# A change to a kernel

A Trainium2 kernel in raw Bass. Each change is traced through the code before it is run; then its result is given, and at the end why.

## The inputs

From the reference program:

~~~python
kernel_name = 'mk_flamingo_gated_d1_seqx_r8_0825c8'
~~~

The reference program's inputs, by name, type and shape:

~~~text
x: float32 [16, 64, 256]
ctx_1024: float32 [16, 64, 128]
g_xattn: float32 [1]
g_ffn: float32 [1]
L0_xattn_Wq: float32 [256, 2048]
L0_xattn_Wk: float32 [128, 2048]
L0_xattn_Wv: float32 [128, 2048]
L0_xattn_Wo: float32 [2048, 256]
L0_xattn_gq: float32 [128]
L0_xattn_gk: float32 [128]
L0_ffn_ln1_w: float32 [256]
L0_ffn_ln2_w: float32 [256]
L0_ffn_wq: float32 [256, 2048]
L0_ffn_wk: float32 [256, 2048]
L0_ffn_wv: float32 [256, 2048]
L0_ffn_wo: float32 [2048, 256]
L0_ffn_gate_w: float32 [16, 256]
L0_ffn_eg_w: float32 [16, 176, 256]
L0_ffn_eu_w: float32 [16, 176, 256]
L0_ffn_ed_w: float32 [16, 256, 176]
L0_ffn_sg_w: float32 [352, 256]
L0_ffn_su_w: float32 [352, 256]
L0_ffn_sd_w: float32 [256, 352]
~~~

## The kernel

This version passes the check below. Parts that the changes do not touch are left out, as marked.

~~~python
from contextlib import ExitStack
import concourse.bass as bass
from concourse import mybir
F32 = mybir.dt.float32
F32R = mybir.dt.float32r
ALU = mybir.AluOpType
ACT = mybir.ActivationFunctionType
AX = mybir.AxisListType.X
P = 128
LN_EXP = "natural_log_exp_and_others"
SEQ = 64
HALVES = 2
# ... lines 13 to 21 left out
class Unit:
    def __init__(self, plan, kind, half, offset, j=0):
        self.plan, self.kind, self.half, self.offset, self.j = plan, kind, half, offset, j
        self.count = plan.counts[kind]
        self.i = j * 2 + offset
        before = half * self.count + offset
        self.parity = before % 2
# ... lines 29 to 31 left out
        self.last = self.static and self.i == self.count - 1
        self.very_first = self.first and half == 0
        self.final = self.last and half == HALVES - 1
# ... lines 35 to 47 left out
    def done(self, back=0):
        return self.j * 2 + (self.half * self.count + self.offset + 1 - back)
    def loads(self):
        return self.pair * 16 + 16
    def parts(self, tokens):
        count = 2 if self.final else 1
        return [(slice(p * tokens // count, (p + 1) * tokens // count), self.done() + p) for p in range(count)]
class Pair:
    def __init__(self, plan, kind, half, i):
        self.plan, self.kind, self.half, self.i = plan, kind, half, i
        self.count = plan.counts[kind]
        self.n = half * self.count + i + 1
        self.first, self.last = i == 0, i == self.count - 1
# ... lines 61 to 79 left out
        kind, half = self.stages[stage_number]
# ... lines 81 to 85 left out
    def piece(self, u, slot=0):
# ... lines 87 to 102 left out
def plan_of(heads, chunks, shared_chunks):
# ... lines 104 to 113 left out
    beside_pairs("a", 1, ("y", 0), stats=(1, 2), rough=(1, 1), refine=(2, 2), norm=(3, 2), sums=(4, 0), root=(4, 1),
                 scale=(5, 2), turn=(6, 0))
# ... lines 116 to 124 left out
def flamingo_layer(nc, x, ctx_t, ctx, head_a, head_b, pair_v, chunk_m, small, out, shared_units):
    TOK, D = x.shape
# ... lines 127 to 129 left out
    E = 16
# ... lines 131 to 134 left out
    HT = TOK // HALVES
    NT = HT // P
    KD = D // P
# ... lines 138 to 142 left out
    GROUP = 32
# ... lines 144 to 150 left out
    PAIR = 2 * P
    MG, MU = 0, D
    M1, M2 = 2 * D, D
    SM_GQ, SM_GK, SM_LN1, SM_LN2, SM_GX, SM_GF, SM_GATE = 0, 1, 2, 4, 6, 7, 8
# ... lines 155 to 157 left out
    SM_W = SM_TIE + E * E
    with ExitStack() as stack:
# ... lines 160 to 165 left out
        sm = sb("sm", [P, SM_W])
# ... lines 167 to 171 left out
        xt = sb("xt", [P, KD, HT])
# ... lines 173 to 191 left out
        wk_hi, wk_lo = halves_of("wk", [P, D])
# ... lines 193 to 210 left out
        gs, gu = ln_k[:].rearrange("p g k -> p (g k)"), r_k[:].rearrange("p g k -> p (g k)")
        hh = raw_a[:, 0:HT]
# ... lines 213 to 227 left out
        bank_s, bank_t, bank_p = psum("bank_s"), psum("bank_t"), psum("bank_p")
        ld_small, ld_rest, ld_ctx, ld_gates = sem("ld_small"), sem("ld_rest"), sem("ld_ctx"), sem("ld_gates")
        ld_ctxt = [sem(f"ld_ctxt{h}") for h in range(HALVES)]
        ld_x = [[sem(f"ld_x{h}_{t}") for t in range(NT)] for h in range(HALVES)]
# ... lines 232 to 238 left out
        st_out = sem("st_out")
        def stage_sems(tag, names):
            return {n: sem(f"{tag}_{n}") for n in names.split()}
        A = stage_sems("a", "wq_hi wq_lo wk_hi wk_lo q_done k_done sq_q sq_k qt kt scores raw scaled max "
                       "sub exp sum inv norm attn_t vo_done vo_hi vo_lo ssk_done ssq_done ssq ln_q qt_1 "
                       "ln_k r_k r_q pv_done pv_hi pv_lo wo_done")
        B = stage_sems("b", "wq_hi wq_lo wk_hi wk_lo wv_hi wv_lo wo_hi wo_lo q_done k_done v_done qt kt vs scores scaled "
                       "max sub exp sum inv norm t_done attn_t pv_done pv_hi pv_lo wo_done")
        M = stage_sems("m", "wg_hi wg_lo wu_hi wu_lo wd_hi wd_lo g_done u_done silu weighted hh hh_hi hh_lo down")
# ... lines 248 to 255 left out
        xt_ready, xt_hi_ready, xt_lo_ready = sem("xt_ready"), sem("xt_hi_ready"), sem("xt_lo_ready")
        logits_sub, logits_exp = sem("logits_sub"), sem("logits_exp")
        unit_w_ready = sem("unit_w_ready")
# ... lines 259 to 262 left out
        down_part, wo_part = sem("down_part"), sem("wo_part")
        out_ready = sem("out_ready")
# ... lines 265 to 270 left out
        stages = {"a": A, "b": B, "m": M}
        plan = plan_of(H, CH, SHARED)
        STAGES = plan.stages
        PREP = {(step, half): n for n, (step, half) in enumerate((s_, h_) for s_ in "xyt" for h_ in range(HALVES))}
        piece_at, run_units = plan.piece, plan.run
        def turn_banks(u):
            return (bank_t, bank_p) if u.kind == "a" else (bank_p, bank_s if u.kind == "b" else bank_t)
# ... lines 278 to 281 left out
        def value_bank(h):
            return (bank_p, bank_t)[h]
        def context_bank(u, j):
            return (bank_k, bank_p, bank_t, bank_v if u.deferred else bank_s)[j]
        def context_of(u, j):
            return context_bank(u, j)[:, 0:HT // 2].rearrange("p (h n q) -> p h n q", h=2, q=SEQ)
# ... lines 288 to 291 left out
        def key_sums_turned(u):
            return u.n > 1 and plan.piece(u.prev())[0] == "turn"
        def key_sums(u):
            return (bank_v if key_sums_turned(u) else bank_p)[:, 0:HT // 2]
        def by_feature(half, k):
            return own[half][:].rearrange("p t (k n) -> p t k n", k=KD)[:, :, k, :]
        def gate_bank(u):
# ... lines 299 to 304 stand in the diff
        @block.sync
        def _(sp):
            def load_a1(u, h):
                sp.dma_start(raw_a1[h], head_a[2 * u.i + h, :, 0:A1]).then_inc(ld_a1[h], 16)
            def load_a2(u, h):
                sp.dma_start(raw_a2[h][:], head_a[2 * u.i + h, :, A1:A1 + A2]).then_inc(ld_a2[h], 16)
            def load_b1(u, h):
                sp.dma_start(raw_b1[h][:], head_b[2 * u.i + h, :, 0:B1]).then_inc(ld_b1[h], 16)
            def load_b2(u, h):
                sp.dma_start(raw_b2[h][:], head_b[2 * u.i + h, :, B1:B1 + B2]).then_inc(ld_b2[h], 16)
            def load_v(u):
                sp.dma_start(raw_v[:], pair_v[u.i]).then_inc(ld_v, 16)
            def load_m1(u):
                sp.dma_start(raw_m1[u.parity][:], chunk_m[bass.ds(u.i, 1), :, 0:M1].rearrange("h p n -> p (h n)")).then_inc(ld_m1[u.parity], 16)
            def load_m2(u):
                sp.dma_start(raw_m2[u.parity][:], chunk_m[bass.ds(u.i, 1), :, M1:M1 + M2].rearrange("h p n -> p (h n)")).then_inc(ld_m2[u.parity], 16)
            def load_x(half, tiles_of=range(NT)):
                for t in tiles_of:
                    sp.dma_start(xs[:, half, t], x_v[half, :, t]).then_inc(ld_x[half][t], 16)
            sp.dma_start(gates[:], small[:, SM_GX:SM_GF + 1]).then_inc(ld_gates, 16)
# ... lines 325 to 329 left out
            for h in range(2):
                load_a1(a0, h)
                if not h:
                    sp.dma_start(ctxt[:, 0:HT], ctx_t[:, 0:HT]).then_inc(ld_ctxt[0], 16)
            for h in range(2):
                load_a2(a0, h)
            sp.dma_start(sm[:, SM_MASK:SM_W], small[:, SM_MASK:SM_W]).then_inc(ld_rest, 16)
            sp.dma_start(ctx_sb[:], ctx).then_inc(ld_ctx, 16)
            def reload_a1(n):
                for h in range(2):
                    sp.wait_ge(A["wq_lo"], numbered("a", n - 1).of(h))
                    sp.wait_ge(A["wk_lo"], numbered("a", n - 1).of(h))
                    load_a1(numbered("a", n), h)
            reload_a1(1)
            sp.dma_start(ctxt[:, HT:TOK], ctx_t[:, HT:TOK]).then_inc(ld_ctxt[1], 16)
# ... lines 345 to 352 left out
            for n in range(1, HALVES * PAIRS):
                if n < PAIRS:
                    sp.wait_ge(A["vo_done"], n)
                    for h in range(2):
                        load_a2(numbered("a", n), h)
                if n + 2 < HALVES * PAIRS:
                    reload_a1(n + 2)
            def reload_b1(n):
                for h in range(2):
                    sp.wait_ge(B["wq_lo"], numbered("b", n - 1).of(h))
                    sp.wait_ge(B["wk_lo"], numbered("b", n - 1).of(h))
                    load_b1(numbered("b", n), h)
            reload_b1(1)
            for n in range(1, HALVES * PAIRS):
                sp.wait_ge(B["wv_lo"], n)
                load_v(numbered("b", n))
                if n + 1 < HALVES * PAIRS:
                    reload_b1(n + 1)
                for h in range(2):
                    sp.wait_ge(B["wo_lo"], numbered("b", n - 1).of(h))
                    load_b2(numbered("b", n), h)
            def move_own(half, n):
                sp.wait_ge(own_ready, half + 1)
# ... lines 376 to 378 left out
                for a in range(n % 2 * 2, n % 2 * 2 + 2):
                    sp.dma_start(place[m * GROUP:(m + 1) * GROUP, :, a, :],
                                 found[a * GROUP:(a + 1) * GROUP, :, m, :]).then_inc(ld_own, 16)
            def refill(half):
                def unit(u):
                    for load, users in ((load_m1, (M["wg_lo"], M["wu_lo"])), (load_m2, (M["wd_lo"],))):
                        for user in users:
                            sp.wait_ge(user, u.done(2))
                        load(u)
                def units(first, pairs):
                    with sp.Fori(0, pairs) as j:
# ... lines 390 to 395 left out
                for n in range(8):
                    unit(Unit(plan, "m", half, beside + n))
                    move_own(half, n)
                units(beside + 8, (CH - beside) // 2 - 4)
                if (CH - start) % 2:
                    unit(Unit(plan, "m", half, CH - 1))
            for half in range(HALVES):
# ... lines 403 to 412 stand in the diff
                ks = ks or range(chunks)
                n = 3 * ks[0]
                for k in ks:
                    cols = slice(k * P, (k + 1) * P)
                    for w, m in ((w_hi, m_hi), (w_hi, m_lo), (w_lo, m_hi)):
                        last = nc.tensor.matmul(bank[:], w[:, cols], m(k), start=n == 0, stop=n == 3 * chunks - 1)
                        n += 1
                return last
            def tokens_hi(u):
                return lambda k: xt_hi[u.half][:, k, :]
            def tokens_lo(u):
                return lambda k: xt_lo[u.half][:, k, :]
            def await_acc(u, bank):
                if u.stage_number:
                    if u.kind == "m" and u.half:
                        pe.wait_ge(out_ready, bank + 1)
                    else:
                        pe.wait_ge(acc_free, 2 * u.stage_number - 1 + bank)
            def add_output(u, h, w_hi, w_lo, tiles_of=slice(NT)):
                hi, lo = pv_hi[:, h], pv_lo[:, h]
                for t in range(NT)[tiles_of]:
                    tok = slice(t * P, (t + 1) * P)
# ... lines 435 to 437 left out
                    for n, (w, m) in enumerate(((hi, w_hi), (hi, w_lo), (lo, w_hi))):
# ... lines 439 to 451 left out
            def last_outputs(u):
# ... lines 453 to 455 left out
                add_output(u, 1, wo_hi[1][:], wo_lo[1][:], slice(0, NT // 2)).then_inc(wo_part, 1)
                add_output(u, 1, wo_hi[1][:], wo_lo[1][:], slice(NT // 2, NT)).then_inc(B["wo_done"], 1)
            def output_chunk(u):
                pe.wait_ge(M["wd_lo"], u.done())
                w_hi, w_lo = wo_hi[u.parity], wo_lo[u.parity]
                hi, lo = pv_hi[:, u.parity], pv_lo[:, u.parity]
                for k in range(KD):
                    cols = slice(k * P, (k + 1) * P)
                    if u.first:
                        await_acc(u, k)
                    for part, number in u.parts(HT):
                        pe.wait_ge(M["hh_lo"], number)
# ... lines 468 to 474 stand in the diff
                if u.needs_tokens:
                    pe.wait_ge(xt_lo_ready, KD * u.tokens_number)
                if not u.in_first_pair:
                    pe.wait_ge(M["silu"], u.done(2))
                pe.wait_ge(M["wg_lo"], u.done())
                project(gate_bank(u), wq_hi[u.parity], wq_lo[u.parity], tokens_hi(u), tokens_lo(u)).then_inc(M["g_done"], 1)
            def project_up(u, ks=range(KD)):
                if not u.in_first_pair:
                    pe.wait_ge(M["hh"], u.done(2))
# ... lines 484 to 489 stand in the diff
                if u.needs_tokens and not h:
                    pe.wait_ge(xt_lo_ready, KD * u.tokens_number)
                if u.kind == "b" and h:
                    pe.wait_ge(B["qt"], u.of(0))
                pe.wait_ge(stage["wq_lo"], u.of(h))
                project(query_bank(u, h), wq_hi[h], wq_lo[h], tokens_hi(u), tokens_lo(u)).then_inc(stage["q_done"], 1)
            def project_keys(u, h):
                stage, bank = stages[u.kind], key_bank(u, h)
                pe.wait_ge(stage["wk_lo"], u.of(h))
                if h and bank is bank_k and u.kind == "b":
                    pe.wait_ge(B["kt"], u.of(0))
                if h and bank is bank_q:
                    pe.wait_ge(B["qt"], u.of(1))
                if u.kind == "a":
                    if u.needs_tokens and not h:
                        pe.wait_ge(ctxt_lo_ready, u.half + 1)
                    toks = slice(u.half * HT, (u.half + 1) * HT)
                    last = project(bank, wk_hi[h], wk_lo[h], lambda k: ctxt_hi[:, toks], lambda k: ctxt_lo[:, toks], 1)
                else:
                    last = project(bank, wk_hi[h], wk_lo[h], tokens_hi(u), tokens_lo(u))
                last.then_inc(stage["k_done"], 1)
            def project_values(u, second_tiles):
# ... lines 512 to 514 left out
                for b in range(NT // 2):
                    t = b + second_tiles * (NT // 2)
                    n = 0
                    for k in range(KD):
                        x_hi, x_lo = (x[u.half][:, k, t * P:(t + 1) * P] for x in (xt_hi, xt_lo))
                        cols = slice(k * PAIR, (k + 1) * PAIR)
                        for m, w in ((x_hi, wv_hi), (x_hi, wv_lo), (x_lo, wv_hi)):
                            last = nc.tensor.matmul(bank_v[:, b * PAIR:(b + 1) * PAIR], m, w[:, cols],
                                                    start=n == 0, stop=n == 3 * KD - 1)
# ... lines 524 to 532 left out
            def norm_q(u):
# ... lines 534 to 537 left out
                for j in range(QUADS):
                    last = nc.tensor.matmul(bank_q[j * GROUP:(j + 1) * GROUP, 0:HT // 2], ones_of[:, 0:GROUP],
# ... lines 540 to 549 left out
            def scores(u):
# ... lines 551 to 554 left out
                if u.kind == "a":
                    pe.wait_ge(A["qt_1"], u.n)
                    for g in range(G):
                        h, part, n = g // 4, g // 2 % 2, g % 2
                        for j in range(QUADS):
                            at = (n * QUADS + j) * SEQ
                            queries = slice(at + part * GROUP, at + (part + 1) * GROUP)
# ... lines 562 to 565 left out
                for g in range(G):
                    part, h, n = g // 4, g // 2 % 2, g % 2
# ... lines 568 to 593 left out
            def head_values(u):
# ... lines 595 to 598 left out
                for g in range(G):
                    h, n = divmod(g, NT)
                    cols = slice(g * SEQ, (g + 1) * SEQ)
                    for c in range(P // SEQ):
                        width = slice(h * P + c * SEQ, h * P + (c + 1) * SEQ)
# ... lines 604 to 614 left out
            def prepare(u):
# ... lines 616 to 621 left out
                if piece == "logits":
                    pe.wait_ge(xt_ready, step[1] + 1)
                    pe.wait_ge(xt_lo_ready, KD * (PREP[step] + 1))
# ... lines 625 to 649 left out
            def place_variance(u):
                pe.wait_ge(eps_ready, u.half + 1)
                variance = eps_var[:, u.half, :].rearrange("p (n t) -> p t n", n=2)
                for j in range(QUADS):
                    for part in range(2):
                        row = j % 2 * SEQ + part * GROUP
                        nc.tensor.matmul(bank_q[j * GROUP:(j + 1) * GROUP, HT // 2 + part * 2:HT // 2 + part * 2 + 2],
# ... lines 657 to 699 left out
            def self_pair(u):
# ... lines 701 to 723 left out
                else:
                    output(prev, 1)
                    pe.wait_ge(unit_w_ready, 1)
                    head_values(u)
            def chunk(u):
                prev, nxt = u.prev(), u.next()
                if nxt:
                    project_gate(nxt)
                if u.very_first:
# ... lines 733 to 738 stand in the diff
                if not late:
                    prepare(u)
                output_chunk(u)
                if late:
                    prepare(u)
            def turn_first_tokens():
                for t in range(NT):
                    pe.wait_ge(first_tokens, t + 1)
                    for k, bank in enumerate((bank_p, bank_t)):
                        last = nc.tensor.transpose(bank[:, t * P:(t + 1) * P], hn[:, t, k * P:(k + 1) * P], ident)
                        if t == NT - 1:
                            last.then_inc(pe_tr, 1)
            def project_first_keys(u):
                def add(h, w, m, part):
                    return nc.tensor.matmul(key_bank(u, h)[:], w[h][:, 0:P], m[:, 0:HT], start=part == 0, stop=part == 2)
                pe.wait_ge(ctxt_hi_ready, 1)
                pe.wait_ge(A["wk_hi"], u.of(0))
                add(0, wk_hi, ctxt_hi, 0)
                pe.wait_ge(A["wk_lo"], u.of(0))
                add(0, wk_lo, ctxt_hi, 1)
                pe.wait_ge(A["wk_hi"], u.of(1))
                add(1, wk_hi, ctxt_hi, 0)
                pe.wait_ge(ctxt_lo_ready, 1)
                add(0, wk_hi, ctxt_lo, 2).then_inc(A["k_done"], 1)
                add(1, wk_hi, ctxt_lo, 1)
                pe.wait_ge(A["wk_lo"], u.of(1))
                add(1, wk_lo, ctxt_hi, 2).then_inc(A["k_done"], 1)
            def project_first_queries(u):
                pe.wait_ge(A["wq_lo"], u.of(0))
                pe.wait_ge(xt_hi_ready, KD)
                for k in range(KD):
                    cols = slice(k * P, (k + 1) * P)
                    for n, w in enumerate((wq_hi[0], wq_lo[0])):
                        nc.tensor.matmul(bank_q[:], w[:, cols], xt_hi[0][:, k, :], start=k == 0 and n == 0, stop=False)
                for k in range(KD):
                    pe.wait_ge(xt_lo_ready, k + 1)
                    last = nc.tensor.matmul(bank_q[:], wq_hi[0][:, k * P:(k + 1) * P], xt_lo[0][:, k, :], start=False,
                                            stop=k == KD - 1)
                last.then_inc(A["q_done"], 1)
            pe.wait_ge(setup_pool, SETUP)
            for _ in range(WARM_UP):
# ... lines 780 to 791 left out
        def _(act_e):
            def rough_root(step):
                act_e.wait_ge(var_ready, PREP[step] + 1 - HALVES)
                act.link(act_e, nc.scalar.activation(st[:, 1, :], st[:, 0, :], ACT.Ln))
                nc.scalar.activation(st[:, 1, :], st[:, 1, :], ACT.Exp, scale=-0.5).then_inc(rough, 1)
            def mean_squares(source):
                for t in range(NT):
                    act.link(act_e, nc.scalar.activation(junk[:], source[:, t, :], ACT.Square, scale=float(D) ** -0.5,
                                                         accum_out=ms[:, t:t + 1]))
            def root_of_squares():
                act.link(act_e, nc.scalar.activation(st[:, 1, :], ms[:], ACT.Ln, bias=eps6[:, 0:1]))
                nc.scalar.activation(st[:, 1, :], st[:, 1, :], ACT.Exp, scale=-0.5).then_inc(rough, 1)
            def take_tokens(step, banks):
                kind, half = step
                for k, bank in enumerate(banks):
                    act_e.wait_ge(pe_tr, KD * PREP[step] + k + 1)
                    def take(target):
                        if kind == "x":
                            return nc.scalar.activation(target[:, k, :], bank[:], ACT.Copy)
                        col = (SM_LN1 if kind == "y" else SM_LN2) + k
                        return nc.scalar.activation(target[:, k, :], bank[:], ACT.Identity, scale=sm[:, col:col + 1])
                    if kind == "t" and not half:
                        last = take(xt)
                    take(xt_hi[half]).then_inc(xt_hi_ready, 1)
                if kind == "t" and not half:
                    last.then_inc(xt_ready, 1)
            def copy_tokens(step, banks, k):
                act_e.wait_ge(pe_gate, step[1])
                act_e.wait_ge(xt_lo_ready, KD * (PREP[step] + 1))
                last = nc.scalar.activation(xt[:, k, :], banks[k][:], ACT.Identity, scale=sm[:, SM_LN2 + k:SM_LN2 + k + 1])
                if k == KD - 1:
                    last.then_inc(xt_ready, 1)
            def prepare(u, slot=0):
                piece, step = piece_at(u, slot)
                if piece == "rough" or piece == "norm" and u.kind == "b":
                    rough_root(step)
                if piece == "root":
                    if u.kind == "m":
                        act_e.preload_act_table_set(LN_EXP)
                    root_of_squares()
                if piece == "sums":
                    if step[0] == "y":
                        act_e.wait_ge(y_ready, step[1] + 1)
                    else:
                        act_e.wait_ge(acc_free, STAGES.index(("b", step[1])) * 2 + 2)
                    mean_squares(ys[:, step[1]])
                if piece == "turn":
                    take_tokens(step, turn_banks(u))
                if piece == "copy":
                    copy_tokens(step, turn_banks(u), 1)
                if piece == "logits":
                    act_e.wait_ge(logits_sub, step[1] + 1)
                    nc.scalar.activation(rt[:, 1], rt[:, 0], ACT.Exp).then_inc(logits_exp, 1)
                if piece == "spread":
                    act_e.wait_ge(pe_cw, step[1] + 1)
                    for g, bank in enumerate(turn_banks(u)):
                        last = nc.scalar.activation(unit_w[step[1]][:, g, :], bank[:], ACT.Copy)
                    last.then_inc(unit_w_ready, 1)
            def square_q(u, h):
                act_e.wait_ge(A["q_done"], u.of(h))
                nc.scalar.activation(sq_q[:, h], query_bank(u, h)[:], ACT.Square, scale=SCALE).then_inc(A["sq_q"], 1)
            def take_second_queries(u):
                nc.scalar.activation(qt[:, 1], query_bank(u, 1)[:], ACT.Copy, scale=gqk[:, 0:1]).then_inc(A["qt_1"], 1)
            def take_k(u, h):
                stage, bank = stages[u.kind], key_bank(u, h)
                act_e.wait_ge(stage["k_done"], u.of(h))
                nc.scalar.activation(kt[:, h], bank[:], ACT.Copy).then_inc(stage["kt"], 1)
            def square_k(u, h):
                act_e.wait_ge(A["kt"], u.of(h))
                nc.scalar.activation(sq_k[:, h], kt[:, h], ACT.Square, scale=SCALE).then_inc(A["sq_k"], 1)
# ... lines 862 to 874 left out
            def root_q(u):
                act_e.wait_ge(A["ln_q"], u.n)
                nc.scalar.activation(r_q[:], ln_q[:], ACT.Exp, scale=-0.5).then_inc(A["r_q"], 1)
            def root_k(u):
                act_e.wait_ge(A["ln_k"], u.n)
                nc.scalar.activation(half_wide[1], half_wide[0], ACT.Exp, scale=-0.5).then_inc(A["r_k"], 1)
# ... lines 881 to 897 left out
            def round_keys(u, h, user):
                act_e.wait_ge(A["k_done"], user.of(h))
                act_e.wait_ge(ld_a1[h], 16 * u.n)
                nc.scalar.activation(wk_hi[h][:, 0:P], raw_a1[h][:, AK:AK + P], ACT.Copy).then_inc(A["wk_hi"], 1)
# ... lines 902 to 905 left out
            def gate(u):
                act_e.wait_ge(M["g_done"], u.done())
                if not u.very_first:
                    act_e.wait_ge(M["weighted"], u.done(1))
                nc.scalar.activation(gs, gate_bank(u)[:], ACT.Silu).then_inc(M["silu"], 1)
            def split_hidden(u):
                if u.in_first_pair:
                    act_e.wait_ge(B["wo_done"], plan.last_of(u.stage_number - 1).of(u.i))
                else:
                    act_e.wait_ge(M["down"], u.done(2))
                for part, number in u.parts(HT):
                    act_e.wait_ge(M["hh"], number)
                    nc.scalar.activation(pv_hi[:, u.parity, part], hh[:, part], ACT.Copy).then_inc(M["hh_hi"], 1)
# ... lines 919 to 975 left out
            def split_down(u):
                if u.in_first_pair:
                    act_e.wait_ge(B["wo_done"], plan.last_of(u.stage_number - 1).of(u.i))
                else:
                    act_e.wait_ge(M["down"], u.done(2))
                act_e.wait_ge(ld_m2[u.parity], u.loads())
                nc.scalar.activation(wo_hi[u.parity][:], raw_m2[u.parity][:], ACT.Copy).then_inc(M["wd_hi"], 1)
            def split_up(u, used):
                act_e.wait_ge(B["k_done"] if u.in_first_pair else M["u_done"], used)
                act_e.wait_ge(ld_m1[u.parity], u.loads())
                nc.scalar.activation(wk_hi[u.parity][:], raw_m1[u.parity][:, MU:MU + D], ACT.Copy).then_inc(M["wu_hi"], 1)
            def chunk(u):
                nxt = u.next()
                after = nxt.next() if nxt else None
                if nxt:
                    gate(nxt)
                if u.very_first:
                    split_hidden(u)
                    split_down(u)
                if nxt:
                    split_down(nxt)
                if after:
                    split_up(after, u.done())
                piece, step = piece_at(u)
                early = piece == "root"
                if early:
                    prepare(u)
                if piece == "copy":
                    copy_tokens(step, turn_banks(u), 0)
                if nxt:
                    split_hidden(nxt)
                if not early:
                    prepare(u)
            def round_first_keys(u, h):
                act_e.wait_ge(ld_a1[h], 16)
                nc.scalar.activation(wk_hi[h][:, 0:P], raw_a1[h][:, AK:AK + P], ACT.Copy).then_inc(A["wk_hi"], 1)
            def split_context(half):
                act_e.wait_ge(ld_ctxt[half], 16)
                toks = slice(half * HT, (half + 1) * HT)
                nc.scalar.activation(ctxt_hi[:, toks], ctxt[:, toks], ACT.Copy).then_inc(ctxt_hi_ready, 1)
            for t in range(1, NT, 2):
                act_e.dma_start(xs[:, 0, t], x_v[0, :, t]).then_inc(ld_x[0][t], 16)
            act_e.dma_start(sm[:, 0:SM_MASK], small[:, 0:SM_MASK]).then_inc(ld_small, 16)
# ... lines 1019 to 1026 left out
            take_tokens(("x", 0), (bank_p, bank_t))
            for h in range(2):
                take_k(start, h)
                square_k(start, h)
            act_e.wait_ge(setup_dve, 1)
            for h in range(2):
                square_q(start, h)
            take_second_queries(start)
            log_k(start)
# ... lines 1036 to 1044 stand in the diff
                dve.link(v, ins)
            roots_taken = Counter(rough)
            def await_root():
                roots_taken.n += 1
                v.wait_ge(rough, roots_taken.n)
            def refined_root():
                link(nc.vector.tensor_tensor(st[:, 3, :], st[:, 0, :], st[:, 1, :], ALU.mult))
                link(nc.vector.tensor_tensor(st[:, 4, :], st[:, 3, :], st[:, 1, :], ALU.mult))
                link(nc.vector.tensor_scalar(st[:, 5, :], st[:, 4, :], -0.5, 1.5, ALU.mult, ALU.add))
                link(nc.vector.tensor_tensor(st[:, 2, :], st[:, 1, :], st[:, 5, :], ALU.mult))
# ... lines 1055 to 1058 left out
            def prepare_piece(piece, step, u=None, between=None):
# ... lines 1060 to 1062 left out
                if piece == "stats":
# ... lines 1064 to 1071 left out
                    if kind == "x":
                        nc.vector.tensor_scalar(eps_var[:, half, :], mv[:, :, 1], 1e-5, 1e-5, ALU.add, ALU.mult)\
# ... lines 1074 to 1076 left out
                if piece == "norm" and kind == "x":
                    if PREP[step]:
                        v.wait_ge(pe_tr, KD * PREP[step])
# ... lines 1080 to 1088 left out
                if piece == "norm" and kind != "x":
                    for t in range(NT):
                        last = nc.vector.tensor_scalar(ys[:, half, t, :], xs[:, half, t, :], mv[:, t, 0:1],
                                                       st[:, 2, t:t + 1], ALU.subtract, ALU.mult)
                    last.then_inc(y_ready, 1)
                if piece in ("scale", "refine_root"):
# ... lines 1095 to 1097 left out
                if piece in ("scale", "apply0", "apply2"):
                    v.wait_ge(pe_tr, KD * PREP[step])
                    tiles_of = {"scale": range(NT), "apply0": range(2), "apply2": range(2, NT)}[piece]
                    for t in tiles_of:
                        last = nc.vector.tensor_scalar(hn[:, t, :], ys[:, half, t, :], st[:, 2, t:t + 1], None, ALU.mult)
# ... lines 1103 to 1106 left out
                if piece == "turn":
                    for k, bank in enumerate(turn_banks(u) if u else (bank_p, bank_t)):
                        v.wait_ge(xt_hi_ready, KD * PREP[step] + k + 1)
                        if kind == "x":
                            last = nc.vector.tensor_tensor(xt_lo[half][:, k, :], bank[:], xt_hi[half][:, k, :],
                                                           ALU.subtract)
                        else:
                            col = (SM_LN1 if kind == "y" else SM_LN2) + k
                            last = nc.vector.scalar_tensor_tensor(xt_lo[half][:, k, :], bank[:], sm[:, col:col + 1],
                                                                  xt_hi[half][:, k, :], ALU.mult, ALU.subtract)
# ... lines 1117 to 1119 left out
                if piece == "logits":
                    v.wait_ge(pe_gate, half + 1)
                    logits = turn_banks(u)[1][:, 0:NT * E].rearrange("p (t e) -> p t e", e=E)
                    link(nc.vector.tensor_reduce(rmax[:, 0, :], logits, AX, ALU.max))
                    nc.vector.tensor_tensor(rt[:, 0], logits, per_expert(rmax[:, 0, :]), ALU.subtract).then_inc(logits_sub, 1)
# ... lines 1125 to 1141 left out
                if piece == "weights":
                    link(nc.vector.tensor_reduce(rmax[:, 3, :], rt[:, 5], AX, ALU.add))
                    link(nc.vector.reciprocal(rmax[:, 1, :], rmax[:, 3, :]))
                    nc.vector.tensor_tensor(cw[:], rt[:, 5].unsqueeze(3).to_broadcast([P, NT, E, UNITS]),
                                            per_expert(rmax[:, 1, :]).unsqueeze(3).to_broadcast([P, NT, E, UNITS]),
                                            ALU.mult).then_inc(cw_ready, 1)
# ... lines 1148 to 1178 left out
            def mask_rest():
                v.wait_ge(ld_rest, 16)
                rest = by_part(sc[:])[:, 0, :, GROUP:SEQ]
                mask = sm[:, SM_MASK:SM_MASK + GROUP].unsqueeze(1).to_broadcast([P, G // 2, GROUP])
                link(nc.vector.tensor_scalar(rest, mask, 0.0, -1e30, ALU.mult, ALU.add))
            def scale_scores(u):
# ... lines 1185 to 1198 left out
                else:
                    for part in range(2):
                        seen = (part + 1) * GROUP
                        mask = sm[:, SM_MASK + SEQ - seen:SM_MASK + SEQ].unsqueeze(1).to_broadcast([P, G // 2, seen])
                        scaled = nc.vector.scalar_tensor_tensor(by_part(sc[:])[:, part, :, 0:seen],
                                                                by_part(found)[:, part, :, 0:seen], SCALE, mask,
                                                                ALU.mult, ALU.add)
# ... lines 1206 to 1215 left out
            def normalise(u):
# ... lines 1217 to 1222 left out
                nc.vector.tensor_tensor(attn[:], ex[:], ex_inv[:].unsqueeze(2).to_broadcast([P, G, SEQ]), ALU.mult)\
# ... lines 1224 to 1230 left out
            def take_q(u, h):
                if u.kind == "a":
                    v.wait_ge(A["sq_q"], u.of(0))
                    nc.vector.tensor_tensor(qt[:, 0], query_bank(u, 0)[:], gqk[:].to_broadcast([P, HT]), ALU.mult)\
# ... lines 1235 to 1238 left out
            def split_queries(u, h, user):
                if user:
                    v.wait_ge(stages[user.kind]["q_done"], user.of(h))
                if u.kind == "a":
                    v.wait_ge(ld_a1[h], 16 * u.n)
                    nc.vector.tensor_copy(wq_hi[h][:], raw_a1[h][:, AQ:AQ + D]).then_inc(A["wq_hi"], 1)
                elif u.kind == "b":
                    v.wait_ge(ld_b1[h], 16 * u.n)
                    nc.vector.tensor_copy(wq_hi[h][:], raw_b1[h][:, 0:D]).then_inc(B["wq_hi"], 1)
                else:
                    v.wait_ge(ld_m1[h], 16)
                    nc.vector.tensor_copy(wq_hi[h][:], raw_m1[h][:, MG:MG + D]).then_inc(M["wg_hi"], 1)
            def split_keys(u, h, user):
                if user and u.kind != "m":
                    v.wait_ge(stages[user.kind]["k_done"], user.of(h))
                if u.kind == "a":
                    nc.vector.tensor_copy(wk_hi[h][:, 0:P], raw_a1[h][:, AK:AK + P]).then_inc(A["wk_hi"], 1)
                elif u.kind == "b":
                    nc.vector.tensor_copy(wk_hi[h][:], raw_b1[h][:, D:2 * D]).then_inc(B["wk_hi"], 1)
            def split_gate(u):
                v.wait_ge(M["g_done"], u.done(2))
                v.wait_ge(ld_m1[u.parity], u.loads())
                nc.vector.tensor_copy(wq_hi[u.parity][:], raw_m1[u.parity][:, MG:MG + D]).then_inc(M["wg_hi"], 1)
# ... lines 1262 to 1271 left out
            def split_value_out(u):
                v.wait_ge(A["vo_hi"], u.n)
                two = slice(2 * u.i, 2 * u.i + 2)
                nc.vector.tensor_tensor(vo_lo[:, two, :], bank_k[:].rearrange("p (h n) -> p h n", h=2), vo_hi[:, two, :],
                                        ALU.subtract).then_inc(A["vo_lo"], 1)
            def weigh_gate(u):
                if u.needs_tokens:
                    v.wait_ge(unit_w_ready, u.half + 1)
                if u.static and u.i >= CH - SHARED:
                    weights = ones[:].to_broadcast([P, HT])
# ... lines 1282 to 1295 stand in the diff
                    nc.vector.tensor_tensor(pv_lo[:, u.parity, part], hh[:, part], pv_hi[:, u.parity, part], ALU.subtract)\
                        .then_inc(M["hh_lo"], 1)
            def read_acc(last):
                kind, half = last.kind, last.half
                by_bank = kind == "b" and half == HALVES - 1
                for b in range(2):
                    if by_bank and b == 0:
                        v.wait_ge(wo_part, 1)
                    elif kind != "m":
# ... lines 1305 to 1314 stand in the diff
                        into = xs[:, half, two]
# ... lines 1316 to 1323 stand in the diff
                                .then_inc(out_ready, 1)
                if kind != "m":
                    v.wait_ge(acc_free, STAGES.index((kind, half)) * 2 + 2)
            def cross_pair(u):
                prev, nxt = u.prev(), u.next()
                after = nxt.next()
                add_variance(u)
# ... lines 1331 to 1343 left out
                prepare_piece(*piece_at(u, 2), u)
                normalise(u)
                turn_weights(u)
                split_queries(after, 0, nxt)
                if after.kind == "b":
                    split_keys(after, 0, nxt)
                prepare_piece(*piece_at(u), u)
                if nxt.kind == "b":
                    take_q(nxt, 1)
                split_queries(after, 1, nxt)
# ... lines 1354 to 1361 left out
            def self_pair(u):
# ... lines 1363 to 1378 left out
                early = piece_at(u)[0] in ("turn", "logits")
                if early:
                    prepare_piece(*piece_at(u), u)
                if nxt.kind == "b":
                    split_queries(after, 0, nxt)
# ... lines 1384 to 1386 left out
                if not early:
                    prepare_piece(*piece_at(u), u)
# ... lines 1389 to 1394 left out
                if nxt.kind == "m":
                    multiply_up(nxt)
                if nxt.kind == "b":
                    split_queries(after, 1, nxt)
                prepare_piece(*piece_at(u, 1), u)
                if nxt.kind == "b":
                    split_keys(after, 1, nxt)
            def chunk(u):
                nxt = u.next()
                after = nxt.next() if nxt else None
                turned_by_scalar = piece_at(u)[0] == "turn"
                if after and piece_at(u.prev())[0] != "turn":
                    split_gate(after)
                if u.very_first:
                    split_hidden(u)
                    read_acc(u.prev())
                if nxt:
                    weigh_gate(nxt)
                    multiply_up(nxt)
                with_scalar = piece_at(u)[0] in ("refine_root", "turn", "logits", "spread")
                if not with_scalar:
                    prepare_piece(*piece_at(u), u)
                if nxt:
                    split_hidden(nxt)
                if with_scalar:
                    prepare_piece(*piece_at(u), u, between=(lambda: split_gate(after.next())) if turned_by_scalar else None)
                if u.last:
                    read_acc(u)
            prepare_piece("stats", ("x", 0))
            start = plan.first_of(0)
            prepare_piece("norm", ("x", 0))
            split_queries(start, 0, None)
            v.wait_ge(ctxt_hi_ready, 1)
            nc.vector.tensor_tensor(ctxt_lo[:, 0:HT], ctxt[:, 0:HT], ctxt_hi[:, 0:HT], ALU.subtract).then_inc(ctxt_lo_ready, 1)
            split_queries(start, 1, None)
            prepare_piece("turn", ("x", 0))
            v.wait_ge(ld_small, 16)
            v.wait_ge(setup_pool, SETUP)
            nc.vector.scalar_tensor_tensor(gqk[:], sm[:, SM_GQ:SM_GQ + 1], SCALE, sm[:, SM_GK:SM_GK + 1],
                                           ALU.mult, ALU.mult).then_inc(setup_dve, 1)
            v.wait_ge(setup_act, 1)
            v.wait_ge(setup_dve, 1)
            second = start.next()
            v.wait_ge(ld_a1[0], 32)
            split_keys(second, 0, start)
            split_queries(second, 0, start)
# ... lines 1441 to 1443 left out
            split_queries(second, 1, start)
# ... lines 1445 to 1448 left out
        def _(pool):
            def rest(lo, raw, hi, signal):
                nc.gpsimd.tensor_tensor(lo, raw, hi, ALU.subtract).then_inc(signal, 1)
            def split_queries(u, h):
                if u.kind == "a":
                    pool.wait_ge(A["wq_hi"], u.of(h))
                    rest(wq_lo[h][:], raw_a1[h][:, AQ:AQ + D], wq_hi[h][:], A["wq_lo"])
                else:
                    pool.wait_ge(B["wq_hi"], u.of(h))
                    rest(wq_lo[h][:], raw_b1[h][:, 0:D], wq_hi[h][:], B["wq_lo"])
            def split_keys(u, h):
                if u.kind == "a":
                    pool.wait_ge(A["wk_hi"], u.of(h))
                    rest(wk_lo[h][:, 0:P], raw_a1[h][:, AK:AK + P], wk_hi[h][:, 0:P], A["wk_lo"])
                else:
                    pool.wait_ge(B["wk_hi"], u.of(h))
                    rest(wk_lo[h][:], raw_b1[h][:, D:2 * D], wk_hi[h][:], B["wk_lo"])
            def split_gate_and_up(u):
                pool.wait_ge(M["wg_hi"], u.done())
                rest(wq_lo[u.parity][:], raw_m1[u.parity][:, MG:MG + D], wq_hi[u.parity][:], M["wg_lo"])
                pool.wait_ge(M["wu_hi"], u.done())
                rest(wk_lo[u.parity][:], raw_m1[u.parity][:, MU:MU + D], wk_hi[u.parity][:], M["wu_lo"])
            def split_down(u):
                pool.wait_ge(M["wd_hi"], u.done())
                rest(wo_lo[u.parity][:], raw_m2[u.parity][:], wo_hi[u.parity][:], M["wd_lo"])
            def split_head(after, h):
                if after.kind == "m":
                    split_gate_and_up(after.next() if h else after)
                else:
                    split_queries(after, h)
                    split_keys(after, h)
            def split_values(u):
                pool.wait_ge(B["wv_hi"], u.n)
                rest(wv_lo[:], raw_v[:], wv_hi[:], B["wv_lo"])
            def split_out(u, h):
                pool.wait_ge(B["wo_hi"], u.of(h))
                rest(wo_lo[h][:], raw_b2[h][:], wo_hi[h][:], B["wo_lo"])
            def cross_pair(u):
# ... lines 1487 to 1492 left out
                if u.n == CONTEXT_AT:
                    pool.wait_ge(ctxt_hi_ready, HALVES)
                    rest(ctxt_lo[:, HT:TOK], ctxt[:, HT:TOK], ctxt_hi[:, HT:TOK], ctxt_lo_ready)
# ... lines 1496 to 1531 left out
def lay_out(i, np):
# ... lines 1533 to 1535 left out
    D = x.shape[1]
# ... lines 1537 to 1551 left out
    E, I, _ = a["L0_ffn_eg_w"].shape
# ... lines 1553 to 1559 left out
    down = in_chunks(a["L0_ffn_ed_w"].transpose(0, 2, 1), a["L0_ffn_sd_w"].T)
# ... lines 1561 to 1569 left out
        np.eye(P, dtype=f), mask, np.broadcast_to(tie, (P, E * E))], axis=1)
# ... lines 1571 to 1583 left out
~~~

## The check

Each version is built for the chip and then run in the instruction-level simulator with its race detector on. The run must end, and the outputs must be finite and agree with the reference within bounds. A version can fail by a data race, a semaphore race, a deadlock, NaN or inf, wrong values, a read of memory that it has not written, or a refusal by the build. The simulator fills memory that was never written with NaN and refuses most reads of bytes that still belong to an earlier tile.

## Change 1, to the kernel above

~~~diff
--- before.py
+++ after.py
@@ -299,6 +299,9 @@
             return (bank_q, bank_v)[u.parity]
         def up_bank(u):
             return (bank_k, bank_s)[u.parity]
+        def up_part(u, p):
+            width = HT // 2 if u.final else HT
+            return (up_bank(u), bank_p)[p][:, p * width:(p + 1) * width]
         x_v = x.rearrange("(h t p) d -> h p t d", h=HALVES, p=P)
         out_v = out.rearrange("(k p) (h t n) -> h k p t n", h=HALVES, p=P, n=P)
         block = stack.enter_context(nc.Block())
@@ -403,10 +406,10 @@
                 refill(half)
             for half in range(HALVES):
                 for b in range(2):
-                    sp.wait_ge(out_ready, 2 * half + b + 1)
-                    toks = slice(0, NT // 2 if half and b else NT)
+                    sp.wait_ge(out_ready, 2 * half + b * (1 + half) + 1)
+                    toks = slice(0, NT // 2 if half else NT)
                     sp.dma_start(out_v[half, b, :, toks], by_feature(half, b)[:, toks]).then_inc(st_out, 16)
-            sp.wait_ge(st_out, 16 * (2 * HALVES + 1))
+            sp.wait_ge(st_out, 16 * (2 * HALVES + 2))
         @block.tensor
         def _(pe):
             def project(bank, w_hi, w_lo, m_hi, m_lo, chunks=KD, ks=None):
@@ -468,7 +471,9 @@
                         for n, (w, m) in enumerate(((w_hi, hi), (w_lo, hi), (w_hi, lo))):
                             last = nc.tensor.matmul(acc[k][:, part], w[:, cols], m[:, part], start=u.first and n == 0, stop=True,
                                                     skip_group_check=True)
-                    if u.last and not k:
+                        if u.final and number - u.done() + k < 2:
+                            last.then_inc(down_part, 1)
+                    if u.last and not u.final and not k:
                         last.then_inc(down_part, 1)
                 last.then_inc(M["down"], 1)
             def project_gate(u):
@@ -484,6 +489,19 @@
                 pe.wait_ge(M["wu_lo"], u.done())
                 last = project(up_bank(u), wk_hi[u.parity], wk_lo[u.parity], tokens_hi(u), tokens_lo(u), ks=ks)
                 if ks[-1] == KD - 1:
+                    last.then_inc(M["u_done"], 1)
+            def project_last_up(u):
+                pe.wait_ge(M["hh"], u.done(2))
+                pe.wait_ge(M["wu_lo"], u.done())
+                pe.wait_ge(unit_w_ready, HALVES)
+                for p, (part, _) in enumerate(u.parts(HT)):
+                    n = 0
+                    for k in range(KD):
+                        cols = slice(k * P, (k + 1) * P)
+                        x_hi, x_lo = tokens_hi(u)(k)[:, part], tokens_lo(u)(k)[:, part]
+                        for w, m in ((wk_hi, x_hi), (wk_hi, x_lo), (wk_lo, x_hi)):
+                            last = nc.tensor.matmul(up_part(u, p), w[u.parity][:, cols], m, start=n == 0, stop=n == 3 * KD - 1)
+                            n += 1
                     last.then_inc(M["u_done"], 1)
             def project_queries(u, h):
                 stage = stages[u.kind]
@@ -733,6 +751,8 @@
                     project_up(nxt, range(1))
                     last_outputs(prev)
                     project_up(nxt, range(1, KD))
+                elif nxt and nxt.final:
+                    project_last_up(nxt)
                 elif nxt:
                     project_up(nxt)
                 late = piece_at(u)[0] == "turn"
@@ -1036,9 +1056,10 @@
             bodies = {"a": cross_pair, "b": self_pair, "m": chunk}
             for kind, half in STAGES:
                 run_units(act_e, kind, half, bodies[kind])
-            act_e.wait_ge(out_ready, 2 * HALVES + 1)
             rest = slice(NT // 2, NT)
-            act_e.dma_start(out_v[HALVES - 1, KD - 1, :, rest], by_feature(HALVES - 1, KD - 1)[:, rest]).then_inc(st_out, 16)
+            for k in range(KD):
+                act_e.wait_ge(out_ready, 2 * (HALVES - 1) + 2 * (k + 1))
+                act_e.dma_start(out_v[HALVES - 1, k, :, rest], by_feature(HALVES - 1, k)[:, rest]).then_inc(st_out, 16)
         @block.vector
         def _(v):
             def link(ins):
@@ -1282,14 +1303,19 @@
                 else:
                     weights = unit_w[u.half][:, u.offset % GROUPS, :]
                 v.wait_ge(M["silu"], u.done())
-                nc.vector.tensor_tensor(gu, gs, weights, ALU.mult).then_inc(M["weighted"], 1)
-            def multiply_up(u):
-                v.wait_ge(M["weighted"], u.done())
-                v.wait_ge(M["u_done"], u.done())
+                for part, number in u.parts(HT):
+                    nc.vector.tensor_tensor(gu[:, part], gs[:, part], weights[:, part], ALU.mult).then_inc(M["weighted"], 1)
+                    if u.final:
+                        multiply_part(u, part, number, number - u.done())
+            def multiply_part(u, part, number, p):
+                v.wait_ge(M["weighted"], number)
+                v.wait_ge(M["u_done"], number)
                 if not u.very_first:
                     v.wait_ge(M["hh_hi"], u.done(1))
-                for part, _ in u.parts(HT):
-                    nc.vector.tensor_tensor(hh[:, part], up_bank(u)[:, part], gu[:, part], ALU.mult).then_inc(M["hh"], 1)
+                nc.vector.tensor_tensor(hh[:, part], up_part(u, p), gu[:, part], ALU.mult).then_inc(M["hh"], 1)
+            def multiply_up(u):
+                if not u.final:
+                    multiply_part(u, slice(0, HT), u.done(), 0)
             def split_hidden(u):
                 for part, number in u.parts(HT):
                     v.wait_ge(M["hh_hi"], number)
@@ -1305,10 +1331,11 @@
                         v.wait_ge(stages[kind]["wo_done"], last.of(1))
                     two = slice(2 * b, 2 * b + 2)
                     part = acc[b][:].rearrange("p (t d) -> p t d", d=D)
-                    if kind == "m" and b == 0:
-                        v.wait_ge(down_part, half + 1)
-                    if kind == "m" and b == 1:
-                        v.wait_ge(M["down"], last.done())
+                    if kind == "m" and not last.final:
+                        if b == 0:
+                            v.wait_ge(down_part, half + 1)
+                        else:
+                            v.wait_ge(M["down"], last.done())
                     if kind == "b":
                         nc.vector.tensor_tensor(ys[:, half, two], part, ys[:, half, two], ALU.add).then_inc(acc_free, 1)
                     if kind == "a":
@@ -1316,8 +1343,12 @@
                         nc.vector.scalar_tensor_tensor(into, part, tg[:, 0:1], into, ALU.mult, ALU.add).then_inc(acc_free, 1)
                     if kind == "m":
                         v.wait_ge(ld_own, 16 * QUADS * QUADS * (half + 1))
-                        count = 2 if half == HALVES - 1 and b else 1
+                        count = 2 if last.final else 1
                         for p in range(count):
+                            if last.final and p + b < 2:
+                                v.wait_ge(down_part, HALVES + 2 * b + p)
+                            elif last.final:
+                                v.wait_ge(M["down"], last.done())
                             toks = slice(p * NT // count, (p + 1) * NT // count)
                             into, found = by_feature(half, b)[:, toks], acc[b][:].rearrange("p (t n) -> p t n", n=P)[:, toks]
                             nc.vector.scalar_tensor_tensor(into, found, tg[:, 1:2], into, ALU.mult, ALU.add)\
~~~

### Trace

1. The diff, hunk by hunk.
- `up_part(u, p)`: `up_bank(u)[:, 0:width]` for p=0, `bank_p[:, width:2*width]` for p=1; width is HT//2 for the final unit.
- Sync stores: new `out_ready` thresholds, half 1 stores half the tiles for both b, `st_out` total 16·6.
- `output_chunk`: more `down_part` increments on the final unit.
- `project_last_up`: two matmul groups, into `up_bank` and `bank_p`; two `u_done` increments.
- PE `chunk`: calls it when `nxt.final`.
- ACT tail: two stores, waiting on `out_ready`.
- DVE `weigh_gate` and `multiply_part`: `weighted` and `hh` per part.
- `read_acc`: waits per (b, p) for the final unit, count 2 for both banks.

2. Shapes. `read_acc` views `acc[b]` as two tiles of D columns and also as NT tiles of P columns. KD=2 follows from the two `SM_LN1` columns and the two turn banks, so D=256. Then `acc[b]` is 512 wide, NT=4 and HT=512: one 2 KiB fp32 bank per partition. `u.parts(512)` on the final unit gives (0:256, N) and (256:512, N+1), with N = `u.done()`. `up_part(u,1)` is `bank_p[:, 256:512]`, in bounds. For other units `up_part(u,0)` is the whole `up_bank`, as before.

3. `out_ready` counts. Half 0 gives 1 (b0) and 2 (b1). Half 1 now gives 3 (b0,p0), 4 (b0,p1), 5 (b1,p0), 6 (b1,p1), all from DVE in order. Sync waits on `2*half + b*(1+half) + 1`: 1, 2, 3, 5, and stores tiles 0:2 in half 1. ACT waits on `2 + 2*(k+1)`: 4 and 6, and stores tiles 2:4. Every tile is stored once, after its writer. The DMAs number 4+2=6, matching `16 * (2 * HALVES + 2)`. `await_acc` uses only values 1 and 2, unchanged.

4. `down_part` counts. Half 0's last unit gives 1. In the final unit, `number - u.done() + k < 2` holds for (k0,p0), (k0,p1), (k1,p0), giving 2, 3, 4. For (k1,p1) the sum is 2, so that matmul carries only `M["down"]`; no instruction gets two increments. The condition sits after the n loop, on the third matmul of the part. `read_acc` waits on `HALVES + 2*b + p`: 2, 3, 4, and `M["down"] >= N` for (1,1). Each wait names the matmul that finishes the columns read. The counts agree.

5. `u_done`, `weighted`, `hh`. Let f be the final unit and u its predecessor. `project_last_up(f)` raises `u_done` to N, then N+1. `weigh_gate(f)` raises `weighted` to N, then `multiply_part` waits for `weighted>=N`, `u_done>=N`, `hh_hi>=N-1` and raises `hh` to N; part 1 does the same with N+1. `gate` waits on `weighted >= u.done(1)`, at most N-1. `split_up(after, u.done())` is not issued once `after` is None, so it waits for at most N-2. PE issues `project_last_up(f)` before `output_chunk(u)`, and its waits `hh>=N-2` and `wu_lo>=N` are those of `project_up`. Can `unit_w_ready >= HALVES` block? `weigh_gate` waits for `u.half + 1` at the `needs_tokens` unit of half 1, so the value 2 exists earlier. No cycle appears.

6. Is `bank_p` free when part 1 is written? `turn_banks` for kind m is `(bank_p, bank_t)`. The readers are `take_tokens`, the DVE "turn" and "logits" pieces, `copy_tokens` and "spread". The "spread" copies end with `last.then_inc(unit_w_ready, 1)`, which `pe.wait_ge(unit_w_ready, HALVES)` covers. The earlier readers precede the PE writes for "spread" in the passing order; the plan lines are left out. Part 0 is read from `up_bank(f)` while PE writes `bank_p`: different banks. Both groups open with `start=n == 0`, each in its own bank. The previous reader of `up_bank(f)` is unit N-2, closed by `pe.wait_ge(M["hh"], u.done(2))`.

7. Operands. `weights[:, part]` slices either `unit_w[...]` or `ones[:].to_broadcast([P, HT])`; the final unit is static and likely shared, so a broadcast pattern is sliced along its free dimension. How the builder treats that is not printed. `hh[:, part] = up_part * gu` has one PSUM input, which is legal. `gu[:, part]` is read after `weighted>=number`, closing the same-engine read-after-write. `gu` part 0 is overwritten after unit u's multiply read it on the same DVE queue; `silu>=N` and the earlier order are as in the old code for that pair.

8. `acc[0]` in the final unit. PE in `output_chunk(f)`, k=0:
- waits `hh_lo>=N`, three matmuls into `acc[0][:, 0:256]`, `down_part`=2;
- waits `hh_lo>=N+1`, three matmuls into `acc[0][:, 256:512]`, `down_part`=3.

DVE in `read_acc(f)`, b=0, p=0: `v.wait_ge(down_part, 2)`, then `scalar_tensor_tensor` reads `acc[0]` tiles 0:2, columns 0:256, all 128 partitions. Is that read ordered against the PE writes to columns 256:512 of the same bank? DVE has not waited for 3. PE waits for nothing from `read_acc`: its only gate is `hh_lo>=N+1`, which `split_hidden(f)` raised during DVE's `chunk(u)`, before `read_acc(f)` begins. So PE runs straight from part 0 into part 1 while DVE starts reading. The bytes are disjoint, but `acc[0]` is one 512-column fp32 bank. The Trainium skill, "PSUM — Partial Sum Buffer", states that two engines on the same bank and quadrant collide even at disjoint columns, with wrong data for the reader, and that PSUM must be guarded by bank and not by address. Nothing printed orders this pair.

9. Did the old waits close this? Before, b=0 waited for `down_part >= half+1`, set after both parts of k=0, and b=1 waited for `M["down"]`. Each bank was complete before any read. The change removes both for the final unit. That the change itself puts part 1 of the up projection in `bank_p`, and not in the other half of `up_bank`, fits the same bank rule. The allocation of `acc` is left out; the whole-bank matmul into `acc[k][:, part]` with 512 columns fixes it as a single bank.

10. `acc[1]` repeats the pattern. DVE (b=1, p=0) waits for `down_part>=4`, reads columns 0:256, while PE writes `acc[1][:, 256:512]` for (k1,p1) with no wait on DVE. This is a second unordered same-bank pair, met after the first.

11. Values apart from the collision. The final unit is not `first`, so `start` is false in `output_chunk` and the accumulation is unchanged. `by_feature(half, b)` writes are per token range and each store follows its `out_ready` value.

12. Weighing. The semaphore counts of steps 3 to 5 agree and show no deadlock, and `bank_p` is closed by the `unit_w_ready` wait. The fault left is the missing order between the DVE read of `acc[0][:, 0:256]` and the PE writes to `acc[0][:, 256:512]`; the edge is absent on every schedule, and `acc[1]` has the same gap. A refusal over the sliced broadcast is possible but rests on unprinted behaviour. The forecast is a PSUM bank conflict reported as a data race in the final unit; the version would pass only if the detector compared bytes and ignored banks.

Verdict before the run: it fails with a data race (chance of passing: 20 in 100).

### Result

The version failed with a data race.

~~~text
PsumBankConflict: PSUM bank conflict (core 0): DVE READ(acc0) and the earlier PE WRITE(acc0) both use PSUM bank 0, partitions 0-31, and nothing orders them: the earlier instruction is PE instruction #4890 and engine DVE is only synchronized with PE instructions through #4887.
Prior Instruction I-6466 :  PE Matmult out=[dt.float32@acc0_set+256:[[512, 128], [1, 256]]] in=[dt.float32r@pv_lo_set+768:[[1024, 128], [1, 256]], dt.float32r@wo_hi1_set:[[256, 128], [1, 128]]] start_tensor_calc=False stop_tensor_calc=True tile_size=(128, 128) tile_position=(0, 0)  update:S[down_part]++1
Current Instruction I-10110 : DVE TensorScalarPtr wait:S[down_part]>=2 out=[dt.float32@vs1_set:[[1024, 128], [256, 2], [1, 128]]] in=[dt.float32@acc0_set:[[512, 128], [1, 256]], dt.float32@tg_set+1:[[2, 128], [1, 1]], dt.float32@vs1_set:[[1024, 128], [256, 2], [1, 128]]] op0=AluOpType.mult reverse0=False op1=AluOpType.add reverse1=False apply_transpose=False is_tensor_scalar_addr=False is_scalar_tensor_tensor=True is_tensor_tensor_scan=False negate_second_output=False  update:S[out_ready]++1
~~~

## Trying a fix

Step 8 found it: #4887 ends part 0 of `acc0`, #4890 ends part 1 at +256, and DVE waits only `S[down_part]>=2`. A repair can wait for the whole bank: `down_part` 3 for `acc[0]`, `M["down"]` for `acc[1]`, step 10's same gap.

~~~diff
--- before.py
+++ after.py
@@ -1346,6 +1346,6 @@
                         count = 2 if last.final else 1
                         for p in range(count):
-                            if last.final and p + b < 2:
-                                v.wait_ge(down_part, HALVES + 2 * b + p)
+                            if last.final and b == 0:
+                                v.wait_ge(down_part, HALVES + 1)
                             elif last.final:
                                 v.wait_ge(M["down"], last.done())
~~~

`down_part` reaches 3 on the last matmul into `acc[0]`, and `M["down"]` comes on the last into `acc[1]`, so each bank is finished before DVE reads it. PE's later increment to 4 follows the counted ones. The four `out_ready` increments and six stores stay. The remaining risk is a fault in the new stores, which the stopped run may not have reached; their counts and bytes agree, so a pass is likely. Chance of passing: 91 in 100.

The patched version passed the check.

The pass confirms that whole-bank waits close the reported pair; the `acc[1]` wait was not tested alone, and the patched version was not run on a chip. It cures the fault without needless order. Given up is reading part 0 of a bank while part 1 is still accumulated; the split up projection, the two-part reads and the six stores stay. The `down_part` increments to 2 and 4 are now named by no wait.

## Why change 1 failed

The deciding rule is in the message and in the Trainium skill, "PSUM — Partial Sum Buffer": two engines must be ordered per bank and quadrant, even on disjoint columns. On a chip such an overlap raises a collision error and readers mostly get wrong data, so a chip would be harmed too whenever the two accesses coincide in time. The kernel before the change also had the two-part matmuls, protected by waits that covered both parts of a bank.

The trace in hindsight. Steps 8 and 10 decided it, and they hold: step 8 named the reported pair. Step 9 is right about the old waits, but its sentence that the change removes both goes too far: the wait on `M["down"]` stays before the second read of `acc[1]`, as step 4 says, and is gone only before the first. The message confirms the 512-column bank that steps 2 and 9 inferred from printed uses of `acc`, its allocation being left out. Step 6 rested partly on left-out plan lines and step 7 on unprinted builder behaviour; the version was built, so the slice `weights[:, part]` was not refused. The first run stopped at `acc[0]` and did not report the `acc[1]` pair of step 10. The patched version orders that pair too, because both reads of `acc[1]` wait on `M["down"]`. Its pass also bears out the `out_ready` and `st_out` counts of step 3, which it left unchanged.

To carry over. When a change moves a completion signal earlier so that VectorE or ScalarE reads part of a PSUM accumulator, check which matmuls still write other columns of that bank and quadrant after the signal. Disjoint columns do not make the pair safe: the reader must wait for every such write, or the write must wait for the read, or the two must use different banks or quadrants.
